# Layer norm, edge sort and two-layer edge-weighted graph message passing

A Trainium2 kernel in raw Bass, and a series of changes to it. Each change is traced through the code, then its result is given.

The kernel sorts 200000 edges into groups of 256 by node block, with scatters through a DRAM table, while a layer norm with Relu runs over 50 tiles of 125 rows. Each of two layers then gathers split rows, sums each group with matmuls into `ps[g % 2]`, and adds the result to the node block's part of `sums`. A three-stage pipeline over 49 blocks (`lead`, `main`, `trail`) then transposes the inputs, computes the hidden sums into `ps` and the output sums into `ps_out`, and stores `z_out`. Each engine has its own instruction stream, and counted semaphores such as `ln_vec`, `turned`, `out_summed` and `emptied` order them. The helper `ge` leaves a wait out when its value is a Python integer of zero or less.

## The inputs

The reference program's inputs, by name, type and shape:

~~~text
x: float32 [6250, 256]
src: int32 [200000]
dst: int32 [200000]
edge_weight1: float32 [200000, 1]
L0_gnn_l0_eW1: float32 [1, 256]
L0_gnn_l0_eb1: float32 [256]
L0_gnn_l0_eW2: float32 [256, 256]
L0_gnn_l0_eb2: float32 [256]
L0_gnn_l0_nW1: float32 [512, 256]
L0_gnn_l0_nb1: float32 [256]
L0_gnn_l0_nW2: float32 [256, 256]
L0_gnn_l0_nb2: float32 [256]
L0_gnn_l1_eW1: float32 [1, 256]
L0_gnn_l1_eb1: float32 [256]
L0_gnn_l1_eW2: float32 [256, 256]
L0_gnn_l1_eb2: float32 [256]
L0_gnn_l1_nW1: float32 [512, 256]
L0_gnn_l1_nb1: float32 [256]
L0_gnn_l1_nW2: float32 [256, 256]
L0_gnn_l1_nb2: float32 [256]
~~~

## The kernel

This version passes the check below. Parts that the changes do not touch are left out, as marked.

~~~python
from contextlib import ExitStack
import concourse.bass as bass
from concourse import mybir
F32 = mybir.dt.float32
BF16 = mybir.dt.bfloat16
I32 = mybir.dt.int32
U32 = mybir.dt.uint32
U16 = mybir.dt.uint16
ALU = mybir.AluOpType
ACT = mybir.ActivationFunctionType
AXX = mybir.AxisListType.X
P = 128
N_NODES = 6250
N_EDGES = 200000
H = 256
HC = H // P
LAYERS = 2
EPS = 1e-5
TINY = 1e-30
BLOCKS = -(-N_NODES // P)
BUCKETS = BLOCKS + 1
GROUP = 2 * P
GROUPS = -(-(N_EDGES // GROUP + BLOCKS) // 4) * 4
TILES = 2 * GROUPS
PASSES = GROUPS // 4
STEP = 8
ECOLS = -(-N_EDGES // (P * 4 * STEP)) * 4 * STEP
STEPS = ECOLS // STEP
ROUNDS = STEPS // 4
FULL_P = N_EDGES // ECOLS
LAST_C = N_EDGES - FULL_P * ECOLS
TCOLS = TILES + -(-(P * ECOLS - N_EDGES) // P)
FILL_REPS = 10
FILL_COLS = TCOLS // FILL_REPS
KEY = 256
NO_NODE = P
LN_ROWS = 125
LN_TILES = N_NODES // LN_ROWS
LAST_ROWS = N_NODES - (BLOCKS - 1) * P
XCOL = HC * 2 * P
DCOL = XCOL + HC * P
BCOLS = DCOL + 4
OPS = 14
def ge(eng, sem, value):
    if not (isinstance(value, int) and value <= 0):
        eng.wait_ge(sem, value)
def hold(eng):
    eng.nop(nofuse=True)
def over_blocks(eng, step):
    step(-1, 1, 0, True, False, False)
    step(0, 0, 0, True, True, False)
    step(1, 1, 1, True, True, True)
    step(2, 0, 1, True, True, True)
    with eng.Fori(0, (BLOCKS - 5) // 2) as pair:
        step(2 * pair + 3, 1, pair + 2, True, True, True)
        step(2 * pair + 4, 0, pair + 2, True, True, True)
    step(BLOCKS - 2, 1, (BLOCKS - 1) // 2, True, True, True)
    step(BLOCKS - 1, 0, (BLOCKS - 1) // 2, False, True, True)
    step(BLOCKS, 1, (BLOCKS + 1) // 2, False, False, True)
def gnn(nc, x, src, dst, ew, eW1, eb1, eW2, eb2, nW1, nb1, nW2, nb2, out):
    table = nc.dram_tensor("sorted_edges", [P * TCOLS, 2], F32, kind="Internal").ap()
    z_rows = nc.dram_tensor("z_rows", [BLOCKS * P, H], F32, kind="Internal").ap()
    split_rows = [nc.dram_tensor(f"split_rows{l}", [rows, 3 * H], BF16, kind="Internal").ap()
                  for l, rows in enumerate((N_NODES, BLOCKS * P))]
    with ExitStack() as ctx:
        def sb(name, shape, dt):
            return ctx.enter_context(nc.sbuf_tensor(name, shape, dt))
        def sem(name):
            return ctx.enter_context(nc.semaphore(name))
# ... lines 70 to 103 left out
        def two(start, n):
            return [work[:, start:start + n], work[:, start + n:start + 2 * n]]
# ... lines 106 to 112 left out
        def early(n, dt=F32):
            v = sums[:, taken[0]:taken[0] + n]
            taken[0] += n
            return v if dt == F32 else v.bitcast(dt)
# ... lines 117 to 159 left out
        def block_sums(b, start, n):
            return sums[:, bass.ds(b * BCOLS + start, n)]
        ps = [ctx.enter_context(nc.psum_tensor(f"ps{i}", [P, 1024], F32)) for i in range(2)]
        ps_d = [ctx.enter_context(nc.psum_tensor(f"ps_d{i}", [P, 512], F32)) for i in range(2)]
        ps_out = [ctx.enter_context(nc.psum_tensor(f"ps_out{i}", [P, 512], F32)) for i in range(2)]
# ... lines 165 to 170 left out
        scattered = [sem("scattered0"), sem("scattered1")]
        ln_in, ln_vec, ln_act, ln_out = map(sem, "ln_in ln_vec ln_act ln_out".split())
        unpacked_v, unpacked_a, cleared = map(sem, "unpacked_v unpacked_a cleared".split())
        weights_in, prep_v, ew2_turned, ew2_kept, we_summed, we_kept, wd_summed, prepared = map(
# ... lines 175 to 177 left out
        landed = [sem(f"landed{g}") for g in range(4)]
        turned, zT_ready, dT_ready, rel_ready, hid_summed, hid_ready, out_summed = map(
            sem, "turned zT_ready dT_ready rel_ready hid_summed hid_ready out_summed".split())
        d_taken, bias_added, z_ready, hi_ready, res_ready, mid_ready, lo_ready = map(
            sem, "d_taken bias_added z_ready hi_ready res_ready mid_ready lo_ready".split())
        x_added, emptied = sem("x_added"), sem("emptied")
        z_loaded, x_loaded, stored = ([sem(f"{n}{i}") for i in range(2)] for n in ("z_loaded", "x_loaded", "stored"))
        fills = [(BLOCKS + 1) // 2, BLOCKS // 2]
        block = ctx.enter_context(nc.Block())
        W_DMAS = 11
        def flat(v):
            return v.rearrange("a n -> (a n)")
        def everywhere(v):
            return v.rearrange("(a n) -> a n", a=1).broadcast_to([P, H])
        @block.sync
        def _(sp):
            def edges(dest, v, done):
                sp.dma_start(dest[0:FULL_P, :], v[0:FULL_P * ECOLS].rearrange("(p c) -> p c", c=ECOLS)
                             ).then_inc(done, 16)
                sp.dma_start(dest[FULL_P:FULL_P + 1, 0:LAST_C],
                             v[FULL_P * ECOLS:N_EDGES].rearrange("(p c) -> p c", p=1)).then_inc(done, 16)
            sp.wait_ge(pads_set, 4)
            edges(src_i, src, src_in)
            edges(dst_i, dst, edges_in)
            edges(a_e, ew.rearrange("e w -> (e w)"), edges_in)
            sp.dma_start(table.rearrange("(p r n) w -> p r (n w)", p=P, r=FILL_REPS),
                         fill[:, :, :].rearrange("p (r c) w -> p r (c w)", r=1)
                         .broadcast_to([P, FILL_REPS, 2 * FILL_COLS])).then_inc(table_filled, 16)
            sp.dma_start(z_rows[N_NODES:BLOCKS * P, :], ln_z[0:BLOCKS * P - N_NODES, :]
                         ).then_inc(table_filled, 16)
            def layernorm(t):
                ge(sp, ln_vec, 6 * t)
                sp.dma_start(ln_x[0:LN_ROWS, :], x[bass.ds(t * LN_ROWS, LN_ROWS), :]).then_inc(ln_in, 16)
                sp.wait_ge(ln_vec, 6 * t + 6)
                sp.dma_start(z_rows[bass.ds(t * LN_ROWS, LN_ROWS), :], ln_z[0:LN_ROWS, :]
                             ).then_inc(ln_out, 16)
                sp.dma_start(split_rows[0][bass.ds(t * LN_ROWS, LN_ROWS), :], ln_split[0:LN_ROWS, :]
                             ).then_inc(ln_out, 16)
            def weights(l):
                for dest, v in ((w_row, flat(eW1[l])), (b_row, eb1[l]), (nb2_row[:, :], nb2[l])):
                    sp.dma_start(dest, everywhere(v)).then_inc(weights_in, 16)
                for dest, v in ((w_col, flat(eW1[l])), (b_col, eb1[l]), (eb2_col, eb2[l]), (nb1_col, nb1[l])):
                    sp.dma_start(dest[:, :], v.rearrange("(c p) -> p c", p=P),
                                 allow_slow_non_contiguous=True).then_inc(weights_in, 16)
                for dest, v in ((wx, nW1[l][0:H, :]), (wa, nW1[l][H:2 * H, :]), (w2, nW2[l]), (ew2_in, eW2[l])):
                    sp.dma_start(dest[:, :, :], v.rearrange("(c p) n -> p c n", p=P)).then_inc(weights_in, 16)
            weights(0)
            sp.wait_ge(table_filled, 32)
            layernorm(0)
            with sp.Fori(1, LN_TILES) as t:
                layernorm(t)
            for h in range(2):
                sp.wait_ge(scattered[h], STEPS // 2 * STEP * 16)
            sp.dma_start(tab, table.rearrange("(p t) w -> p t w", p=P)[:, 0:TILES, :]).then_inc(table_in, 16)
            for l in range(LAYERS):
                first = l * BLOCKS
                last = l == LAYERS - 1
                sp.wait_ge(added, (l + 1) * GROUPS)
                def mlp_io(b, i, turn, lead, main, trail):
                    if lead:
                        ge(sp, bias_added, first + b)
                        ge(sp, turned, first + b)
                        sp.dma_start(z_in[1 - i], z_rows[bass.ds((b + 1) * P, P), :]).then_inc(z_loaded[1 - i], 16)
                        if last:
                            ge(sp, x_added, b)
                            if isinstance(b, int) and b + 1 == BLOCKS - 1:
                                sp.dma_start(x_in[1 - i][0:LAST_ROWS, :], x[(b + 1) * P:N_NODES, :]
                                             ).then_inc(x_loaded[1 - i], 16)
                            else:
                                sp.dma_start(x_in[1 - i], x[bass.ds((b + 1) * P, P), :]).then_inc(x_loaded[1 - i], 16)
                    if trail:
                        if last:
                            ge(sp, z_ready, first + b)
                            if isinstance(b, int) and b == BLOCKS:
                                sp.dma_start(out[(b - 1) * P:N_NODES, :], z_out[1 - i][0:LAST_ROWS, :]
                                             ).then_inc(stored[1 - i], 16)
                            else:
                                sp.dma_start(out[bass.ds((b - 1) * P, P), :], z_out[1 - i]).then_inc(stored[1 - i], 16)
                        else:
                            ge(sp, lo_ready, b)
                            sp.dma_start(z_rows[bass.ds((b - 1) * P, P), :], z_out[1 - i]).then_inc(stored[1 - i], 16)
                            sp.dma_start(split_rows[l + 1][bass.ds((b - 1) * P, P), :], z_split[1 - i]
                                         ).then_inc(stored[1 - i], 16)
# ... lines 261 to 266 left out
        def _(pool):
            tail = slice(P // 4 * 3, P)
            pool.memset(src_i[tail, LAST_C:ECOLS], BLOCKS * P).then_inc(pads_set, 1)
            pool.memset(dst_i[tail, LAST_C:ECOLS], 0).then_inc(pads_set, 1)
            pool.memset(a_e[tail, LAST_C:ECOLS], 0.0).then_inc(pads_set, 1)
# ... lines 272 to 281 left out
            pool.affine_select(out=later[:, :], in_=ones[:, :], compare_op=ALU.is_gt, fill=0.0, base=0,
                               pattern=[[1, P]], channel_multiplier=-1).then_inc(consts, 1)
            pool.affine_select(out=ident[:, :], in_=ones[:, :], compare_op=ALU.is_equal, fill=0.0, base=0,
                               pattern=[[1, P]], channel_multiplier=-1).then_inc(consts, 1)
            pool.memset(parts[:, :, 0:1], 1.0).then_inc(consts, 1)
            pool.memset(sums[:, early_end:BLOCKS * BCOLS], 0.0).then_inc(cleared, 1)
            pool.wait_ge(table_filled, 32)
            def scatter(s, h):
                pool.wait_ge(rows_ready, s + 1)
                pool.wait_ge(recs_ready, s + 1)
                hold(pool)
                for j in range(STEP):
                    pool.indirect_dma_start(
                        table, bass.IndirectOffsetOnAxis(ap=row_now[:, h, j:j + 1], axis=0),
                        rec_now[:, h, j, :], None).then_inc(scattered[h], 16)
            with pool.Fori(0, STEPS // 2) as i:
                for h in range(2):
                    scatter(2 * i + h, h)
            for l in range(LAYERS):
                first = l * GROUPS
                if l == 0:
                    pool.wait_ge(ln_out, 32 * LN_TILES)
                else:
                    for i in range(2):
                        pool.wait_ge(stored[i], 32 * fills[i] * l)
                pool.wait_ge(prepared, l + 1)
                def gather(k, g):
                    ge(pool, group_done, first + k - 3)
                    pool.wait_ge(staged, first + k + 1)
                    hold(pool)
                    for j in range(2):
                        pool.indirect_dma_start(
                            gath[:, g, j, :], None, split_rows[l],
                            bass.IndirectOffsetOnAxis(ap=idx_now[:, g, j:j + 1], axis=0)
                        ).then_inc(landed[g], 16)
                for g in range(4):
                    gather(g, g)
                if l == 0:
                    pool.wait_ge(unpacked_v, 6)
                    pool.wait_ge(unpacked_a, 6)
                    pool.memset(sums[:, early_end // 2:early_end], 0.0).then_inc(cleared, 1)
                with pool.Fori(1, PASSES) as i:
                    for g in range(4):
                        gather(4 * i + g, g)
# ... lines 326 to 328 left out
                def bias_and_clear(b, i, turn, lead, main, trail):
# ... lines 330 to 341 left out
                    if trail and not last:
# ... lines 343 to 345 left out
                        pool.tensor_copy(block_sums(b - 1, 0, DCOL), zero_col[:, :].broadcast_to([P, DCOL])
                                         ).then_inc(emptied, 1)
                over_blocks(pool, bias_and_clear)
        @block.vector
        def _(dve):
# ... lines 351 to 380 left out
            dve.wait_ge(bases, 2)
            dve.tensor_copy(prod[:, 0, :], ps[0][:, 0:BUCKETS]).then_inc(ran, 1)
            dve.wait_ge(ran, 1)
            dve.scalar_tensor_tensor(run[:, 0, 0:BLOCKS], ps[1][:, 0:BLOCKS], float(GROUP), prod[:, 0, 0:BLOCKS],
                                     ALU.mult, ALU.add).then_inc(ran, 1)
            dve.tensor_scalar(run[:, 0, BLOCKS:BUCKETS], prod[:, 0, BLOCKS:BUCKETS], float(GROUPS * GROUP), None,
                              ALU.add).then_inc(ran, 1)
            dve.tensor_copy(quot_f[0:BLOCKS, :], ps[1][0:BLOCKS, 512:513]).then_inc(ran, 1)
            dve.wait_ge(ran, 4)
            dve.wait_ge(consts_v, 2)
# ... lines 391 to 393 left out
            for n in range(2):
                dve.tensor_scalar(group_block[:, n * GROUPS // 2:(n + 1) * GROUPS // 2],
                                  ps[n][0:1, 0:GROUPS // 2], -1.0, None, ALU.add).then_inc(blocks_known, 1)
            def rank(s, h, i):
                done = s * OPS
# ... lines 399 to 404 left out
                for j in range(STEP - 1):
                    dve.wait_ge(ranked, done + 1 + j)
                    dve.tensor_tensor(run[:, j + 1, :], run[:, j, :], hot[:, j, :], ALU.add).then_inc(ranked, 1)
                dve.wait_ge(ranked, done + STEP)
                dve.tensor_tensor(prod[:, :, :], run[:, :, :], hot[:, :, :], ALU.mult).then_inc(ranked, 1)
                dve.wait_ge(ranked, done + STEP + 1)
                dve.tensor_reduce(pos_f[:, :], prod[:, :, :], AXX, ALU.add).then_inc(ranked, 1)
                dve.tensor_tensor(run[:, 0, :], run[:, STEP - 1, :], hot[:, STEP - 1, :], ALU.add
                                  ).then_inc(ranked, 1)
# ... lines 414 to 420 left out
                dve.scalar_tensor_tensor(row_now[:, h, :], pos_p[:, :], float(TCOLS), pos_c[:, :],
                                         ALU.mult, ALU.add).then_inc(rows_ready, 1)
            def layernorm(t):
                done = 6 * t
                rows = slice(0, LN_ROWS)
                dve.wait_ge(ln_in, 16 * (t + 1))
                dve.bn_stats(ln_stats[rows, :], ln_x[rows, :]).then_inc(ln_vec, 1)
                dve.wait_ge(ln_vec, done + 1)
                hold(dve)
                dve.bn_aggr(ln_mv[rows, :], ln_stats[rows, :]).then_inc(ln_vec, 1)
                dve.wait_ge(ln_act, 4 * t + 1)
                dve.reciprocal(ln_rstd[rows, :], ln_std[rows, :]).then_inc(ln_vec, 1)
                dve.wait_ge(ln_vec, done + 3)
                dve.tensor_scalar(ln_y[rows, :], ln_x[rows, :], ln_mv[rows, 0:1], ln_rstd[rows, 0:1],
                                  ALU.subtract, ALU.mult).then_inc(ln_vec, 1)
                dve.wait_ge(ln_act, 4 * t + 3)
                dve.tensor_tensor(ln_r[rows, :], ln_z[rows, :], ln_split[rows, 0:H], ALU.subtract
                                  ).then_inc(ln_vec, 1)
                dve.wait_ge(ln_vec, done + 5)
                dve.wait_ge(ln_act, 4 * t + 4)
                dve.tensor_tensor(ln_split[rows, 2 * H:3 * H], ln_r[rows, :], ln_split[rows, H:2 * H],
                                  ALU.subtract).then_inc(ln_vec, 1)
            def four_steps(o):
                for r in range(4):
                    rank(4 * o + r, r % 2, 2 * o + r // 2)
                layernorm(o)
            dve.wait_ge(ran, 4)
            four_steps(0)
            with dve.Fori(1, ROUNDS) as o:
                four_steps(o)
            for t in range(ROUNDS, LN_TILES):
                layernorm(t)
            dve.wait_ge(table_in, 16)
            dve.tensor_copy(key_i[:, :], tab[:, :, 0]).then_inc(unpacked_v, 1)
# ... lines 455 to 467 left out
            for l in range(LAYERS):
# ... lines 469 to 490 left out
                for c in range(HC):
                    dve.tensor_scalar(d_cols[:, c, 0:1], b_col[:, c:c + 1], 0.5, None, ALU.mult
                                      ).then_inc(prep_v, 1)
                    dve.tensor_copy(d_cols[:, 2 + c, 0:1], eb2_col[:, c:c + 1]).then_inc(prep_v, 1)
                    dve.tensor_scalar(d_cols[:, c, 1:4], w_col[:, c:c + 1].broadcast_to([P, 3]), 0.5, None,
                                      ALU.mult).then_inc(prep_v, 1)
                dve.wait_ge(ew2_turned, l + 1)
                dve.tensor_copy(ew2_T[:, :, :].rearrange("p c n -> p (c n)"), ps[0][:, 0:HC * H]
                                ).then_inc(ew2_kept, 1)
                dve.wait_ge(we_summed, l + 1)
                dve.tensor_copy(we[:, :, :].rearrange("p c n -> p (c n)"), ps[1][:, 0:HC * H]).then_inc(we_kept, 1)
                dve.wait_ge(wd_summed, l + 1)
                dve.tensor_copy(wd[:, :], ps[0][0:4, 512:512 + H]).then_inc(prep_v, 1)
                dve.wait_ge(prep_v, done + 19)
                dve.wait_ge(we_kept, l + 1)
                dve.sem_inc(prepared, 1)
                first = l * GROUPS
                dve.wait_ge(cleared, 3)
                ge(dve, emptied, l * BLOCKS)
                def one_hots(k, g):
                    ge(dve, group_done, first + k - 1)
                    for j in range(2):
                        t = 2 * k + j
                        to = hots[:, g % 2, j, :]
                        node = local[:, bass.ds(t, 1)]
                        dve.tensor_scalar(to[:, 0:P], iota_b[:, :], node, None, ALU.is_equal)
                        for q in range(1, 4):
                            op = dve.tensor_scalar(to[:, q * P:(q + 1) * P], iota_b[:, :], node,
                                                   parts[:, bass.ds(t, 1), q], ALU.is_equal, ALU.mult)
                    op.then_inc(hots_ready, 1)
                def add(k, g):
                    at = dve.value_load(group_block[0:1, bass.ds(k, 1)], min_val=0, max_val=BLOCKS - 1)
                    n = BCOLS if l == 0 else DCOL
                    ge(dve, added, first + k)
                    dve.wait_ge(group_done, first + k + 1)
                    dve.tensor_tensor(block_sums(at, 0, n), block_sums(at, 0, n), ps[g % 2][:, 0:n], ALU.add
                                      ).then_inc(added, 1)
                def body(i, gs):
                    for g in range(4):
                        if g in gs:
                            one_hots(4 * i + g + 1, g + 1)
                        add(4 * i + g, g)
                one_hots(0, 0)
                body(0, range(4))
                with dve.Fori(1, PASSES - 1) as i:
                    body(i, range(4))
                body(PASSES - 1, range(3))
                mlp_first = l * BLOCKS
                last = l == LAYERS - 1
                dve.wait_ge(added, (l + 1) * GROUPS)
                def mlp(b, i, turn, lead, main, trail):
                    if lead:
                        f = mlp_first + b + 1
                        ge(dve, turned, f - 1)
                        dve.tensor_copy(d_in[:, 1 - i, :], block_sums(b + 1, DCOL, 4)).then_inc(d_taken, 1)
                        dve.wait_ge(turned, f + 1)
                        ge(dve, hid_summed, f - 1)
                        dve.tensor_copy(d_T[1 - i], ps_d[1 - i][0:4, 0:P]).then_inc(dT_ready, 1)
                        ge(dve, rel_ready, 4 * f)
                        for c in range(HC):
                            dve.tensor_scalar(scaled[:, c * P:(c + 1) * P], block_sums(b + 1, 2 * c * P + P, P),
                                              wh_col[:, c:c + 1], None, ALU.mult).then_inc(rel_ready, 1)
                        dve.wait_ge(rel_ready, 4 * f + 2)
                        for c in range(HC):
                            dve.scalar_tensor_tensor(rel[1 - i][:, c * P:(c + 1) * P],
                                                     block_sums(b + 1, 2 * c * P, P), bh_col[:, c:c + 1],
                                                     scaled[:, c * P:(c + 1) * P], ALU.mult, ALU.add
                                                     ).then_inc(rel_ready, 1)
                    if trail:
                        f = mlp_first + b - 1
                        dve.wait_ge(out_summed, f + 1)
                        if last:
                            dve.wait_ge(x_added, b)
                            ge(dve, stored[1 - i], 32 * l * fills[1 - i] + 16 * (turn - 1))
                        else:
                            dve.wait_ge(bias_added, f + 1)
                            ge(dve, stored[1 - i], 32 * (l * fills[1 - i] + turn - 1))
                        dve.tensor_tensor(z_out[1 - i], ps_out[1 - i][:, 0:H], z_bias[1 - i], ALU.add
                                          ).then_inc(z_ready, 1)
                        if not last:
                            dve.wait_ge(hi_ready, f + 1)
                            dve.wait_ge(z_ready, f + 1)
                            dve.tensor_tensor(residue, z_out[1 - i], z_split[1 - i][:, 0:H], ALU.subtract
                                              ).then_inc(res_ready, 1)
                            dve.wait_ge(mid_ready, f + 1)
                            dve.wait_ge(res_ready, f + 1)
                            dve.tensor_tensor(z_split[1 - i][:, 2 * H:3 * H], residue, z_split[1 - i][:, H:2 * H],
                                              ALU.subtract).then_inc(lo_ready, 1)
                over_blocks(dve, mlp)
        @block.scalar
        def _(act):
            def records(s, h, i):
                ge(act, scattered[h], STEP * 16 * i)
                hold(act)
                act.activation(rec_now[:, h, :, 0], key_f[:, bass.ds(s * STEP, STEP)], ACT.Copy)
                act.activation(rec_now[:, h, :, 1], a_e[:, bass.ds(s * STEP, STEP)], ACT.Copy
                               ).then_inc(recs_ready, 1)
            def layernorm(t):
                rows = slice(0, LN_ROWS)
                act.wait_ge(ln_vec, 6 * t + 2)
                act.activation(ln_std[rows, :], ln_mv[rows, 1:2], ACT.Sqrt, bias=eps_col[rows, :]
                               ).then_inc(ln_act, 1)
                act.wait_ge(ln_vec, 6 * t + 4)
                ge(act, ln_out, 32 * t)
                act.activation(ln_z[rows, :], ln_y[rows, :], ACT.Relu).then_inc(ln_act, 1)
                act.activation(ln_split[rows, 0:H], ln_y[rows, :], ACT.Relu).then_inc(ln_act, 1)
                act.wait_ge(ln_vec, 6 * t + 5)
                act.activation(ln_split[rows, H:2 * H], ln_r[rows, :], ACT.Copy).then_inc(ln_act, 1)
            def four_steps(o):
                for r in range(4):
                    records(4 * o + r, r % 2, 2 * o + r // 2)
                layernorm(o)
            act.wait_ge(keyed, 5)
            act.wait_ge(table_filled, 32)
            four_steps(0)
            with act.Fori(1, ROUNDS) as o:
                four_steps(o)
            for t in range(ROUNDS, LN_TILES):
                layernorm(t)
            act.wait_ge(table_in, 16)
            act.activation(a_all[:, :], tab[:, :, 1], ACT.Copy).then_inc(unpacked_a, 1)
            act.activation(parts[:, :, 1], tab[:, :, 1], ACT.Copy).then_inc(unpacked_a, 1)
# ... lines 613 to 618 left out
            for l in range(LAYERS):
                first = l * GROUPS
                act.wait_ge(prepared, l + 1)
                def stage(k, g, i):
                    ge(act, landed[g], 32 * (l * PASSES + i))
                    hold(act)
                    act.activation(idx_now[:, g, :], dst_all[:, bass.ds(2 * k, 2)], ACT.Copy).then_inc(staged, 1)
                def sign_rows(k, g):
                    ge(act, group_done, first + k - 1)
                    hold(act)
                    for j in range(2):
                        op = act.activation(signs[:, g % 2, j, :], thresh[:, :], ACT.Sign,
                                            bias=a_all[:, bass.ds(2 * k + j, 1)], scale=-1.0)
                    op.then_inc(signs_ready, 1)
                for g in range(4):
                    stage(g, g, 0)
                for g in range(4):
                    sign_rows(g, g)
                    stage(4 + g, g, 1)
                with act.Fori(1, PASSES - 1) as i:
                    for g in range(4):
                        sign_rows(4 * i + g, g)
                        stage(4 * i + 4 + g, g, i + 1)
                for g in range(4):
                    sign_rows(GROUPS - 4 + g, g)
                mlp_first = l * BLOCKS
                last = l == LAYERS - 1
                act.wait_ge(added, (l + 1) * GROUPS)
                def mlp(b, i, turn, lead, main, trail):
                    if lead:
                        act.wait_ge(turned, mlp_first + b + 2)
                        ge(act, hid_summed, mlp_first + b)
                        act.activation(z_T[1 - i], ps[1 - i][:, 0:H], ACT.Copy).then_inc(zT_ready, 1)
                    if main:
                        act.wait_ge(hid_summed, mlp_first + b + 1)
                        ge(act, out_summed, mlp_first + b - 1)
                        for c in range(HC):
                            op = act.activation(hid[i][:, c * P:(c + 1) * P],
                                                ps[i][:, 512 + c * P:512 + (c + 1) * P], ACT.Relu,
                                                bias=nb1_col[:, c:c + 1])
                        op.then_inc(hid_ready, 1)
                    if trail and not last:
                        f = mlp_first + b - 1
                        act.wait_ge(z_ready, f + 1)
                        ge(act, stored[1 - i], 32 * (l * fills[1 - i] + turn - 1))
                        act.activation(z_split[1 - i][:, 0:H], z_out[1 - i], ACT.Copy).then_inc(hi_ready, 1)
                        act.wait_ge(res_ready, f + 1)
                        act.activation(z_split[1 - i][:, H:2 * H], residue, ACT.Copy).then_inc(mid_ready, 1)
                over_blocks(act, mlp)
        @block.tensor
        def _(pe):
            pe.wait_ge(consts, 9)
            pe.wait_ge(counted, BUCKETS)
            pe.matmul(ps[0][:, 0:BUCKETS], later[:, :], counts[:, :], start=True, stop=True).then_inc(totals, 1)
            pe.matmul(ps[0][0:BUCKETS, 512:513], counts[:, :], ones[:, 0:1], start=True, stop=True
                      ).then_inc(totals, 1)
            pe.wait_ge(quot, 4)
            pe.matmul(ps[1][:, 0:BUCKETS], quot_rows[0:BUCKETS, :], later[0:BUCKETS, 0:BUCKETS],
                      start=True, stop=True).then_inc(bases, 1)
            pe.matmul(ps[1][0:BUCKETS, 512:513], later[0:BUCKETS, 0:BUCKETS], quot_f[0:BUCKETS, :],
                      start=True, stop=True).then_inc(bases, 1)
            pe.wait_ge(starts, 1)
            for n in range(2):
                op = pe.matmul(ps[n][0:1, 0:GROUPS // 2], ones[0:BLOCKS, 0:1],
                               started[0:BLOCKS, n * GROUPS // 2:(n + 1) * GROUPS // 2], start=True, stop=True)
            op.then_inc(grouped, 1)
            for l in range(LAYERS):
                pe.wait_ge(blocks_known, 2)
                pe.wait_ge(weights_in, 16 * W_DMAS * (l + 1))
                for m in range(HC):
                    for c in range(HC):
                        op = pe.transpose(ps[0][:, m * H + c * P:m * H + (c + 1) * P],
                                          ew2_in[:, c, m * P:(m + 1) * P], ident[:, :])
                op.then_inc(ew2_turned, 1)
                pe.wait_ge(ew2_kept, l + 1)
                for c in range(HC):
                    for m in range(HC):
                        op = pe.matmul(ps[1][:, c * H:(c + 1) * H], ew2_T[:, m, c * P:(c + 1) * P], wa[:, m, :],
                                       start=(m == 0), stop=(m == HC - 1))
                op.then_inc(we_summed, 1)
                pe.wait_ge(we_kept, l + 1)
                pe.wait_ge(prep_v, 19 * l + 18)
                for c in range(HC):
                    pe.matmul(ps[0][0:4, 512:512 + H], d_cols[:, c, :], we[:, c, :], start=(c == 0), stop=False)
                for c in range(HC):
                    op = pe.matmul(ps[0][0:4, 512:512 + H], d_cols[:, 2 + c, :], wa[:, c, :], start=False,
                                   stop=(c == HC - 1))
                op.then_inc(wd_summed, 1)
                pe.wait_ge(prepared, l + 1)
                first = l * GROUPS
                def group(k, g, i):
                    pe.wait_ge(hots_ready, first + k + 1)
                    pe.wait_ge(signs_ready, first + k + 1)
                    ge(pe, added, first + k - 1)
                    acc = ps[g % 2]
                    for j in range(2):
                        hot_j = hots[:, g % 2, j, :]
# ... lines 716 to 737 left out
                for g in range(4):
                    group(g, g, 0)
                with pe.Fori(1, PASSES) as i:
                    for g in range(4):
                        group(4 * i + g, g, i)
                mlp_first = l * BLOCKS
                last = l == LAYERS - 1
                pe.wait_ge(added, (l + 1) * GROUPS)
                def mlp(b, i, turn, lead, main, trail):
                    if lead:
                        f = mlp_first + b + 1
                        pe.wait_ge(z_loaded[1 - i], 16 * (l * fills[1 - i] + turn + 1))
                        pe.wait_ge(d_taken, f + 1)
                        ge(pe, zT_ready, f - 1)
                        ge(pe, dT_ready, f - 1)
                        for c in range(HC):
                            pe.transpose(ps[1 - i][:, c * P:(c + 1) * P], z_in[1 - i][:, c * P:(c + 1) * P],
                                         ident[:, :])
                        pe.transpose(ps_d[1 - i][0:4, 0:P], d_in[:, 1 - i, :], ident[:, :]
                                     ).then_inc(turned, 1)
                    if main:
                        f = mlp_first + b
                        pe.wait_ge(zT_ready, f + 1)
                        pe.wait_ge(dT_ready, f + 1)
                        pe.wait_ge(rel_ready, 4 * (f + 1))
                        ge(pe, hid_ready, f - 1)
                        ge(pe, z_ready, f - 1)
                        for n in range(HC):
                            fs = slice(n * P, (n + 1) * P)
                            to = ps[i][:, 512 + n * P:512 + (n + 1) * P]
                            for c in range(HC):
                                pe.matmul(to, wa[:, c, fs], block_sums(b, XCOL + c * P, P), start=(c == 0),
                                          stop=False)
                                pe.matmul(to, wx[:, c, fs], z_T[i][:, c * P:(c + 1) * P], start=False, stop=False)
                                pe.matmul(to, we[:, c, fs], rel[i][:, c * P:(c + 1) * P], start=False, stop=False)
                            op = pe.matmul(to, wd[:, fs], d_T[i], start=False, stop=True)
                        op.then_inc(hid_summed, 1)
                    if trail:
                        f = mlp_first + b - 1
                        pe.wait_ge(hid_ready, f + 1)
                        for c in range(HC):
                            op = pe.matmul(ps_out[1 - i][:, 0:H], hid[1 - i][:, c * P:(c + 1) * P], w2[:, c, :],
                                           start=(c == 0), stop=(c == HC - 1))
                        op.then_inc(out_summed, 1)
                over_blocks(pe, mlp)
_LAYER = ("eW1", "eb1", "eW2", "eb2", "nW1", "nb1", "nW2", "nb2")
def kernel(**inputs):
    import numpy as _np
    import concourse.bacc as _bacc
    from concourse import mybir as _mybir
    from concourse.bass_utils import run_bass_kernel_spmd as _run
    nc = _bacc.Bacc("TRN2", target_bir_lowering=False, num_devices=1)
    arrays = {}
    def given(name):
        a = _np.ascontiguousarray(inputs[name])
        arrays[f"in_{name}"] = a
        return nc.dram_tensor(f"in_{name}", a.shape, _mybir.dt.from_np(a.dtype), kind="ExternalInput").ap()
    edges = [given(name) for name in ("x", "src", "dst", "edge_weight1")]
    weights = [[given(f"L0_gnn_l{l}_{name}") for l in range(LAYERS)] for name in _LAYER]
    out = nc.dram_tensor("out_0", (N_NODES, H), _mybir.dt.float32, kind="ExternalOutput").ap()
# ... lines 798 to 801 left out
~~~

## The check

Each version is built for the chip and then run in the instruction-level simulator with its race detector on. The run must end, and the outputs must be finite and agree with the reference within bounds. A version can fail by a data race (a PSUM bank conflict among them), a semaphore race, a deadlock, NaN or inf, wrong values, a read of memory that it has not written, or a refusal by the build. The simulator fills memory that was never written with NaN and refuses most reads of bytes that still belong to an earlier tile.

## Change 1, to the kernel above

~~~diff
--- before.py
+++ after.py
@@ -206,7 +206,7 @@
             sp.dma_start(z_rows[N_NODES:BLOCKS * P, :], ln_z[0:BLOCKS * P - N_NODES, :]
                          ).then_inc(table_filled, 16)
             def layernorm(t):
-                ge(sp, ln_vec, 6 * t)
+                sp.wait_ge(ln_vec, 6 * t)
                 sp.dma_start(ln_x[0:LN_ROWS, :], x[bass.ds(t * LN_ROWS, LN_ROWS), :]).then_inc(ln_in, 16)
                 sp.wait_ge(ln_vec, 6 * t + 6)
                 sp.dma_start(z_rows[bass.ds(t * LN_ROWS, LN_ROWS), :], ln_z[0:LN_ROWS, :]
@@ -223,8 +223,7 @@
                     sp.dma_start(dest[:, :, :], v.rearrange("(c p) n -> p c n", p=P)).then_inc(weights_in, 16)
             weights(0)
             sp.wait_ge(table_filled, 32)
-            layernorm(0)
-            with sp.Fori(1, LN_TILES) as t:
+            with sp.Fori(0, LN_TILES) as t:
                 layernorm(t)
             for h in range(2):
                 sp.wait_ge(scattered[h], STEPS // 2 * STEP * 16)
~~~

The change folds the peeled first call of the sync engine's `layernorm` into a single loop from 0 to `LN_TILES` and replaces its `ge` wait on `ln_vec` with a direct `wait_ge`. Two things are to be checked: whether the wait on `ln_vec` for `6 * t` is satisfied at once when `t` is 0, and whether each later load of `ln_x` follows the last vector read of the previous tile.

On the first of the 50 trips (`LN_TILES` = 6250 / 125) `sp.wait_ge(ln_vec, 6 * t)` compares `ln_vec` with 0. A count of 0 meets that without any increment. This matters because the vector engine's `bn_stats` for tile 0 first waits for `ln_in` at 16, which this very load supplies. The load issues once `table_filled` has reached 32 and the loop is entered.

The vector engine's `layernorm(t)` increments `ln_vec` six times. It reads `ln_x` in the first of those operations, `bn_stats`, and in the fourth, the `tensor_scalar` into `ln_y`. Tile `t` starts only at `ln_in` of `16 * (t + 1)`, so its increments cannot precede load `t`, and a count of `6 * t` means that all six operations of every earlier tile have completed.

Load 1 thus waits for 6, after both reads of tile 0. The previous trip's `6 * t + 6` already asks for the same number. The vector side runs 49 rounds and one tail tile, so the last wait, for 300, is met by 50 times 6.

Verdict: it passes the check.

Result: the version passed the check.

## Change 2, on top of change 1

~~~diff
--- before.py
+++ after.py
@@ -564,7 +564,7 @@
                         else:
                             dve.wait_ge(bias_added, f + 1)
                             ge(dve, stored[1 - i], 32 * (l * fills[1 - i] + turn - 1))
-                        dve.tensor_tensor(z_out[1 - i], ps_out[1 - i][:, 0:H], z_bias[1 - i], ALU.add
+                        dve.tensor_tensor(z_out[1 - i], ps[1 - i][:, 768:768 + H], z_bias[1 - i], ALU.add
                                           ).then_inc(z_ready, 1)
                         if not last:
                             dve.wait_ge(hi_ready, f + 1)
@@ -590,7 +590,7 @@
                 act.activation(ln_std[rows, :], ln_mv[rows, 1:2], ACT.Sqrt, bias=eps_col[rows, :]
                                ).then_inc(ln_act, 1)
                 act.wait_ge(ln_vec, 6 * t + 4)
-                ge(act, ln_out, 32 * t)
+                act.wait_ge(ln_out, 32 * t)
                 act.activation(ln_z[rows, :], ln_y[rows, :], ACT.Relu).then_inc(ln_act, 1)
                 act.activation(ln_split[rows, 0:H], ln_y[rows, :], ACT.Relu).then_inc(ln_act, 1)
                 act.wait_ge(ln_vec, 6 * t + 5)
~~~

The change makes the vector engine's `z_out` addition read columns 768 to 1023 of `ps[1 - i]` instead of `ps_out[1 - i]`, and makes the scalar engine's `ln_out` wait a direct `wait_ge`. Two things are to be checked: whether the wait on `ln_out` is satisfied when `t` is 0, and whether those columns hold the sums that `out_summed` announces.

`ln_out` gains 32 per tile from the sync engine's two stores, and `act.wait_ge(ln_out, 32 * t)` asks for 0 when `t` is 0. A count of 0 meets that, so the first Relu into `ln_z` goes ahead. For later tiles the value is positive and `ge` emitted the same wait.

`out_summed` is incremented by the `w2` matmuls, whose destination is `ps_out[1 - i][:, 0:H]`. The addition now takes columns 768 to 1023 of `ps[1 - i]`. In that tensor the pipeline's transposes write columns 0 to 255 and the hidden sums 512 to 767. The edge sums that `add` takes are `BCOLS` = 772 columns wide in layer 0. They share only columns 768 to 771 with the new operand; the other 252 columns lie past all three ranges.

The first trail is `step(1, 1, 1, True, True, True)`, so the operand lies in `ps[0]`. The vector engine waits for `out_summed` and `bias_added` at 1, which announce other data, and then reads 252 unwritten columns. On a chip it would add leftover bytes.

Verdict: it reads memory that it has not written, or goes out of bounds.

Result: the version read memory that it had not written, or went out of bounds.

~~~text
RuntimeError: Attempt to read data for psum tensor ps0 (id: 1) accessed memory that's partially uninitialized
~~~

## Change 3, to the kernel above

~~~diff
--- before.py
+++ after.py
@@ -545,7 +545,7 @@
                         dve.tensor_copy(d_in[:, 1 - i, :], block_sums(b + 1, DCOL, 4)).then_inc(d_taken, 1)
                         dve.wait_ge(turned, f + 1)
                         ge(dve, hid_summed, f - 1)
-                        dve.tensor_copy(d_T[1 - i], ps_d[1 - i][0:4, 0:P]).then_inc(dT_ready, 1)
+                        dve.tensor_copy(d_T[1 - i], ps[1 - i][0:4, H:H + P]).then_inc(dT_ready, 1)
                         ge(dve, rel_ready, 4 * f)
                         for c in range(HC):
                             dve.tensor_scalar(scaled[:, c * P:(c + 1) * P], block_sums(b + 1, 2 * c * P + P, P),
~~~

The change makes the vector engine's copy into `d_T[1 - i]` read `ps[1 - i][0:4, H:H + P]` instead of `ps_d[1 - i][0:4, 0:P]`. Two things are to be checked: whether the vector read stays apart from the scalar engine's `z_T` read of the same bank of `ps[1 - i]`, and whether the columns read hold the transposed `d_in` once `turned` reaches `f + 1`.

`ps[i]` is `[P, 1024]` in F32, 4096 bytes per partition, so it spans two 2 KiB banks, and columns 0 to 511 share the first. The scalar engine's `z_T` operation reads columns 0 to 255 on 128 partitions. The vector copy now reads columns 256 to 383 on partitions 0 to 3, in the same bank and the same quadrant.

In `step(-1, 1, 0, True, False, False)` both read `ps[0]`. The scalar engine waits for `turned` at `mlp_first + b + 2` = 1, and the vector engine for `turned` at `f + 1` = 1. Both `hid_summed` waits have the value -1 and are dropped by `ge`. One increment releases both reads, and neither side waits for the other's `zT_ready` or `dT_ready`. The Trainium skill's page "PSUM — Partial Sum Buffer" says that two engines on one bank and quadrant collide, two reads included, and that the hardware does not arbitrate.

The columns are wrong as well: `turned` announces the transposed `d_in` in `ps_d[0]`, while columns 256 to 383 lie in the range where `add` finds edge sums. That would show only when outputs are compared; the collision comes in the first lead step.

Verdict: it fails with a data race.

Result: the version failed with a data race.

~~~text
PsumBankConflict: PSUM bank conflict (core 0): Activation READ(ps0) and the earlier DVE READ(ps0) both use PSUM bank 0, partitions 0-31, and nothing orders them: the earlier instruction is DVE instruction #10826 and engine Activation is only synchronized with DVE instructions through #10825. Two engines may not access one 2048-byte PSUM bank within the same 32-partition quadrant at the same time, reads included and whether or not their bytes overlap (here partitions 0-3 on DVE and 0-127 on Activation): the bank is one single-ported RAM per partition and the hardware does not arbitrate. On trn2 the NEFF runs to completion and NRT reports TRAINIUM_NC_ERROR_TYPE_PSUM_COLLISION (NRT_EXEC_COMPLETED_WITH_ERR, code 1004), a colliding read can return corrupted data and a colliding Activation or DVE write is mostly dropped; measured for every pairing of a PE write, an Activation read or write and a DVE read or write in one block, clean across quadrants and across banks. Order the two with a semaphore wait, or put them on different banks. (neuron-cc's scheduler fences such pairs, in a pass concourse does not run; Tile serializes the accesses to each PSUM bank.)
[cut]
~~~

## Change 4, on top of change 1

~~~diff
--- before.py
+++ after.py
@@ -505,7 +505,6 @@
                 dve.sem_inc(prepared, 1)
                 first = l * GROUPS
                 dve.wait_ge(cleared, 3)
-                ge(dve, emptied, l * BLOCKS)
                 def one_hots(k, g):
                     ge(dve, group_done, first + k - 1)
                     for j in range(2):
@@ -590,7 +589,7 @@
                 act.activation(ln_std[rows, :], ln_mv[rows, 1:2], ACT.Sqrt, bias=eps_col[rows, :]
                                ).then_inc(ln_act, 1)
                 act.wait_ge(ln_vec, 6 * t + 4)
-                ge(act, ln_out, 32 * t)
+                act.wait_ge(ln_out, 32 * t)
                 act.activation(ln_z[rows, :], ln_y[rows, :], ACT.Relu).then_inc(ln_act, 1)
                 act.activation(ln_split[rows, 0:H], ln_y[rows, :], ACT.Relu).then_inc(ln_act, 1)
                 act.wait_ge(ln_vec, 6 * t + 5)
~~~

The change removes the vector engine's wait on `emptied` before each layer's `one_hots` and `add` work, and makes the scalar engine's `ln_out` wait a direct `wait_ge`. Two things are to be checked: whether every clear of `block_sums` in the first layer is ordered before the second layer's `add` by some remaining semaphore, and whether the `ln_out` wait is satisfied when `t` is 0.

In the first layer the Pool clears one block per trail step with `pool.tensor_copy(block_sums(b - 1, 0, DCOL), ...)`. For `b` from 1 to 49 that makes 49 clears, each reported by `.then_inc(emptied, 1)`. In the second layer `add` reads and writes the same 768 columns of `sums`. The deleted wait asked for `l * BLOCKS` = 49 first.

Of the waits left before `add`, `cleared` at 3 was already met before the first layer's additions, `added` counts the vector engine's own work, and `group_done` counts the tensor engine's groups. The Pool's second-layer gathers follow the last clear in program order only. The Trainium skill's page "GPSIMD Engine Reference" says that completion does not hold back the next Pool instruction, so a gather's data does not show that a clear has ended. The last clears in `sums` and the later `add` on those blocks are unordered, which is a race. On a chip the clears may well end in time; the missing order is what the detector refuses.

The `ln_out` wait is for 0 at `t` = 0 and is met at once.

Verdict: it fails with a data race.

Result: the version failed with a data race.

~~~text
RaceCondition: Single-core race (core 0)
READ(sums) without proper synchronization with prior op WRITE(sums) which is Pool instruction #3348, but this READ is only synchronized with Pool instructions through #3347.
Prior Instruction I-562 :  PL TensorCopy out=[dt.float32@sums_set+35512:[[37828, 128], [1, 768]]] in=[dt.float32@zero_col_set:[[1, 128], [0, 768]]]  update:S[emptied]++1
Current Instruction I-2415 : DVE TensorTensor out=[dt.float32@sums_set:R[DVE_tmp_2420][[37828, 128], [1, 768]]] in=[dt.float32@sums_set:R[DVE_tmp_2420][[37828, 128], [1, 768]], dt.float32@ps0_set:[[1024, 128], [1, 768]]] op=AluOpType.add  update:S[added]++1
~~~
